# A change to a kernel

A Trainium2 kernel in Tile. Each change is traced through the code before it is run; then its result is given, and at the end why.

## The inputs

From the reference program:

~~~python
kernel_name = 'mk_adaln_d2_jaxref_r8_c41b63'
~~~

The reference program's inputs, by name, type and shape:

~~~text
L0_attn_x: float32 [8, 512, 128]
L0_attn_Wq: float32 [128, 128]
L0_attn_bq: float32 [128]
L0_attn_Aq: float32 [8, 128]
L0_attn_Bq: float32 [128, 8]
L0_attn_Wk: float32 [128, 128]
L0_attn_bk: float32 [128]
L0_attn_Ak: float32 [8, 128]
L0_attn_Bk: float32 [128, 8]
L0_attn_Wv: float32 [128, 128]
L0_attn_bv: float32 [128]
L0_attn_Av: float32 [8, 128]
L0_attn_Bv: float32 [128, 8]
L0_attn_Wo: float32 [128, 128]
L0_attn_bo: float32 [128]
L0_attn_Ao: float32 [8, 128]
L0_attn_Bo: float32 [128, 8]
L0_ffn_w_router: float32 [8, 128]
L0_ffn_W1: float32 [8, 512, 128]
L0_ffn_b1: float32 [8, 512]
L0_ffn_W2: float32 [8, 128, 512]
L0_ffn_b2: float32 [8, 128]
L0_ffn_Ws1: float32 [512, 128]
L0_ffn_bs1: float32 [512]
L0_ffn_Ws2: float32 [128, 512]
L0_ffn_bs2: float32 [128]
L0_c: float32 [8, 128]
L0_wmod: float32 [128, 768]
L1_attn_conv_w: float32 [128, 1, 4]
L1_attn_conv_b: float32 [128]
L1_attn_Win: float32 [128, 80]
L1_attn_b_in: float32 [80]
L1_attn_Wout: float32 [16, 128]
L1_attn_b_out: float32 [128]
L1_attn_A_log: float32 [16]
L1_ffn_dw_kernel: float32 [128, 1, 3]
L1_ffn_dw_bias: float32 [128]
L1_ffn_pw_w: float32 [128, 128]
L1_ffn_pw_b: float32 [128]
L1_ffn_router_w: float32 [8, 128]
L1_ffn_router_b: float32 [8]
L1_ffn_expert_w: float32 [8, 128, 128]
L1_ffn_expert_b: float32 [8, 128]
L1_ffn_out_w: float32 [128, 128]
L1_ffn_out_b: float32 [128]
L1_ffn_norm_w: float32 [128]
L1_ffn_ff_down_w: float32 [32, 128]
L1_ffn_ff_down_b: float32 [32]
L1_ffn_ff_up_w: float32 [128, 32]
L1_ffn_ff_up_b: float32 [128]
L1_c: float32 [8, 128]
L1_wmod: float32 [128, 768]
~~~

## The kernel

This version passes the check below. Parts that the changes do not touch are left out, as marked.

~~~python
import math
from contextlib import ExitStack
import concourse.bass as bass
import concourse.tile as tile
from concourse import mybir
from concourse.masks import make_identity
from concourse._compat import with_exitstack
from concourse.bass import IndirectOffsetOnAxis
FP = mybir.dt.float32
I32 = mybir.dt.int32
U32 = mybir.dt.uint32
AF = mybir.ActivationFunctionType
ALU = mybir.AluOpType
AX = mybir.AxisListType
PSUM = bass.MemoryType.PSUM
B, S, D = 8, 512, 128
P = 128
NC4 = S // P
NT = B * NC4
NE, NF = 8, 4
# ... lines 21 to 28 left out
CAP = tuple(n * S for n in PB)
NBLK = tuple(2 * n * S // BLK + NE - 1 for n in PB)
# ... lines 31 to 34 left out
for _name, _w in (
    ("bq", 1), ("bk", 1), ("bv", 1), ("bo", 1), ("bs2", 1), ("conv_b", 1), ("b_out", 1), ("dw_bias", 1),
    ("pw_b", 1), ("out_b", 1), ("norm_w", 1), ("ff_up_b", 1),
# ... lines 38 to 41 left out
NCOLS = _n
class InOrder:
    def __init__(self, engine, pin):
        self.engine, self.pin = engine, pin
    def __getattr__(self, name):
        call = getattr(self.engine, name)
        return lambda *args, **kwargs: self.pin(call(*args, **kwargs))
@with_exitstack
def tile_adaln_two_blocks(
    ctx: ExitStack,
    tc: tile.TileContext,
    x_in: bass.AP,
    pcols: bass.AP,
    wqkvo: bass.AP,
    lora: bass.AP,
    wmod: bass.AP,
    wrout: bass.AP,
    w1t: bass.AP,
    w2t: bass.AP,
    b2: bass.AP,
    win: bass.AP,
    ssm: bass.AP,
    l1w: bass.AP,
    rb: bass.AP,
    fdt: bass.AP,
    fut: bass.AP,
    fdb: bass.AP,
    out: bass.AP,
):
    nc = tc.nc
    pin = tc.keep_in_program_order
    V, A, G, Q = (InOrder(e, pin) for e in (nc.vector, nc.scalar, nc.gpsimd, nc.sync))
    T = nc.tensor
    const = ctx.enter_context(tc.tile_pool(name="const", bufs=1))
    stat = ctx.enter_context(tc.tile_pool(name="stat", bufs=4))
    def ct(shape, name):
        return const.tile(shape, FP, tag=name, name=name)
    pc = ct([P, NCOLS], "pc")
    Q.dma_start(out=pc, in_=pcols)
    xs = [ct([P, NC4, D], f"x{b}") for b in range(B)]
    def load_x(b):
        Q.dma_start(out=xs[b], in_=x_in[b].rearrange("(c p) d -> p c d", p=P))
    load_x(0)
    ident = ct([P, P], "ident")
    make_identity(nc, ident)
    wrout_sb = ct([P, 2, NE], "wrout_sb")
    b2_sb = ct([NE + 1, D], "b2_sb")
    ws1 = ct([P, NF * P], "ws1")
    ws2 = ct([P, NF, D], "ws2")
    win_sb = ct([P, 80], "win_sb")
    ssm_sb = ct([16, 6 + D], "ssm_sb")
# ... lines 93 to 100 stand in the diff
        c_bs2 = COLS["bs2"][0]
        Q.dma_start(out=b2_sb[NE : NE + 1, :], in_=pcols[:, c_bs2 : c_bs2 + 1].rearrange("p o -> o p"))
        Q.dma_start(out=ws1, in_=w1t[:, NE, :])
        Q.dma_start(out=ws2, in_=w2t[:, NE, :, :])
        Q.dma_start(out=win_sb, in_=win)
        Q.dma_start(out=ssm_sb, in_=ssm)
# ... lines 107 to 114 stand in the diff
    tri = ct([P, NE, NE], "tri")
    V.memset(tri, 0.0)
    for e in range(1, NE):
        V.memset(tri[:, e, 0:e], 1.0)
    ones = ct([P, P], "ones")
    V.memset(ones, 1.0)
    before = ct([P, P], "before")
    V.tensor_tensor_scan(before, ones, ident, 0.0, ALU.mult, ALU.add)
    V.tensor_sub(before, before, ident)
    count = ct([P, NBLK[0]], "count")
    V.tensor_tensor_scan(count, ones[:, 0 : NBLK[0]], ones[:, 0 : NBLK[0]], 0.0, ALU.mult, ALU.add)
    V.tensor_scalar(count, count, -1.0, None, ALU.add)
    mhalf = ct([P, NC4], "mhalf")
    V.memset(mhalf, -0.5)
    heads = ident.rearrange("p (j m d) -> p m j d", j=4, m=4, d=HD)
    mask = ct([P, 4], "mask")
    V.tensor_reduce(mask, heads, AX.XY, ALU.add)
    spare = ct([P, 4], "spare")
    V.tensor_reduce(spare, heads[:, :, :, 0], AX.X, ALU.add)
    zero = ct([P, 1], "zero")
    V.memset(zero, 0.0)
    zeros = ct([P, P], "zeros")
    V.memset(zeros, 0.0)
    mpads = []
    for m in range(4):
        mp = ct([P, NC4, P], f"mpad{m}")
        G.memset(mp, 0.0)
        mpads.append(mp)
    wqk = ct([P, 4, D], "wqk")
    bqs = ct([P, 1], "bqs")
    boe = ct([P, 1], "boe")
    sc_t = ct([P, 16], "silu_c")
    mod0 = ct([P, 6, B], "mod0")
    mod1 = ct([P, 6, B], "mod1")
    ga_rows = ct([P, B, D], "ga_rows")
    gab_rows = ct([P, B, D], "gab_rows")
    sb_rows = ct([P, B, D], "sb_rows")
    cb_rows = ct([P, B, D], "cb_rows")
    def new_stats(name):
        return ct([P, NT, 2], f"mv_{name}"), ct([P, NT], f"rstd_{name}")
    def stats(xap, mv, b):
        for c in range(NC4):
            st = stat.tile([P, 6], FP, tag="bnst", name="bnst")
            V.bn_stats(st, xap[:, c, :])
            V.bn_aggr(mv[:, b * NC4 + c, :], st)
    def modulate(dst, pt, mod, ks, kc, b):
        A.activation(
            dst,
            pt.rearrange("p c t -> p (c t)"),
            AF.Identity,
            bias=mod[:, ks, b : b + 1],
            scale=mod[:, kc, b : b + 1],
        )
    def folded(out, src):
        lead, n = list(src.shape[1:-1]), src.shape[-1]
        flat_n = math.prod(lead)
        names = "abc"[: len(lead)]
        sizes = dict(zip(names, lead))
        while n > 1:
            n //= 2
            if n > 1:
                dst = stat.tile([P, NC4 * NE * n], FP, tag=f"fold{n}", name=f"fold{n}", bufs=1)[:, 0 : flat_n * n]
                dst = dst.rearrange(f"p ({' '.join(names)} n) -> p {' '.join(names)} n", n=n, **sizes)
            else:
                dst = out.unsqueeze(len(lead) + 1)
            cut = (slice(None),) * (1 + len(lead))
            G.tensor_tensor(dst, src[cut + (slice(0, n),)], src[cut + (slice(n, 2 * n),)], ALU.add)
            src = dst
    def ranks(p, pool, on):
        shape = [P, NC4, NE, NE]
        pj = p.unsqueeze(2).to_broadcast(shape)
        pe = p.unsqueeze(3).to_broadcast(shape)
        gt = pool.tile(shape, FP, tag="rk_gt", name="rk_gt", bufs=1)
        eq = pool.tile(shape, FP, tag="rk_eq", name="rk_eq", bufs=1)
        V.tensor_tensor(gt, pj, pe, ALU.is_gt)
        V.tensor_tensor(eq, pj, pe, ALU.is_equal)
        G.tensor_tensor(eq, eq, tri.unsqueeze(1).to_broadcast(shape), ALU.mult)
# ... lines 192 to 198 left out
    def bc8(t):
        return t.unsqueeze(2).to_broadcast([P, NC4, NE])
    def root_begin(r, var, eps, scale=None, on=None):
        on = on or V
        v = stat.tile([P, NC4], FP, tag="var4", name="var4", bufs=8)
# ... lines 204 to 209 left out
    def root_end(r, v, on=None):
        on = on or V
        if on is V:
            q = stat.tile([P, NC4], FP, tag="var4", name="q4", bufs=8)
# ... lines 214 to 224 left out
    g_rows = [dram.tile([NE, S], FP, tag=f"g_rows{b}", name=f"g_rows{b}") for b in range(B)]
    m_rows = [dram.tile([B, D], FP, tag=f"m_rows{k}", name=f"m_rows{k}") for k in range(9)]
    h_chan = [dram.tile([P, S], FP, tag=f"h_chan{b}", name=f"h_chan{b}") for b in range(B)]
# ... lines 228 to 235 left out
    with tc.tile_pool(name="at", bufs=2) as at, tc.tile_pool(name="sc", bufs=4, space=PSUM) as psc, tc.tile_pool(
        name="mx", bufs=2, space=PSUM
    ) as pmx:
# ... lines 239 to 246 left out
        def pair(name):
            return pmx.tile([P, 2, S], FP, tag="mx", name=name)
        def bank(name):
            return psc.tile([P, NC4, P], FP, tag="sc", name=name)
        def flat(ps):
            return ps.rearrange("p c t -> p (c t)")
        def early(shape, name):
            return ate.tile([shape[0], S], FP, tag="es", name=name, bufs=ES)[:, 0 : shape[1]]
        wq_sb = early([P, S], "wq_sb")
        A.dma_start(out=wq_sb, in_=wqkvo.rearrange("p n d -> p (n d)"))
        lora_sb = [early([8, S], f"lora{i}") for i in range(2)]
# ... lines 258 to 260 left out
        for layer in range(2):
            parts = []
            for c0 in range(0, 6 * D, S):
                w = min(S, 6 * D - c0)
                t = early([P, w], f"wmod{layer}")
                Q.dma_start(out=t, in_=wmod[:, layer, c0 : c0 + w])
# ... lines 267 to 272 left out
        def silu_c():
            A.activation(sc_t, col("c0", 0, 16), AF.Silu)
        def modulation(layer, mod):
            pmv = flat(bank("pm0"))
# ... lines 277 to 289 left out
        def clamp(mod, scale):
            for k in (2, 5):
                g = mod[:, k, :]
                mag = stat.tile([P, B], FP, tag="mag", name="mag")
# ... lines 294 to 299 left out
        def low_rank():
            pl = bank("plr")
            for n in range(4):
                q = slice(n * D, (n + 1) * D)
                pin(T.matmul(pl[:, n, :], lhsT=lora_sb[0][:, q], rhs=lora_sb[1][:, q], start=True, stop=True))
            V.scalar_tensor_tensor(
                wqk.rearrange("p n d -> p (n d)"), flat(pl), LORA_SCALE, wq_sb, ALU.mult, ALU.add
            )
            V.tensor_scalar(bqs, col("bq"), QSCALE, None, ALU.mult)
        gab = ct([P, B], "gab")
        def out_bias():
            pe = bank("pe0")
            pin(T.matmul(pe[:, 0, 0:1], lhsT=wqk[:, 3, :], rhs=col("bv"), start=True, stop=True))
            V.tensor_add(boe, pe[:, 0, 0:1], col("bo"))
            V.tensor_scalar(gab, mod0[:, 2, :], boe, None, ALU.mult)
        def mod_rows(src, n):
            pg = bank("prow")
# ... lines 317 to 319 left out
            Q.dma_start(out=m_rows[n], in_=row)
        def mod_rows_in(dst, n):
            Q.dma_start(out=dst, in_=m_rows[n].partition_broadcast(P))
        batch, group, es_of, part_of = {}, {}, {}, {}
        def load_stats(b, c):
            st = stat.tile([P, 6], FP, tag="bnst", name="bnst")
# ... lines 326 to 333 left out
        def keep_busy(n):
            ps = bank("idle")
            for _ in range(n):
                pin(T.matmul(ps[:, 0, :], lhsT=ident, rhs=ident, start=True, stop=True))
        def load_batch(b, step):
            if step == 0:
                xh = ate.tile([P, NC4, D], FP, tag="xh", name="xh")
                for c in range(NC4):
                    i = b * NC4 + c
                    (V if b == 0 else G).tensor_scalar(
                        xh[:, c, :], xs[b][:, c, :], mv1[:, i, 0:1], rs1[:, i : i + 1], ALU.subtract, ALU.mult
                    )
                batch[b] = {"xh": xh}
            elif step == 1:
                G.tensor_tensor(xs[b], xs[b], gab_rows[:, b : b + 1, :].to_broadcast([P, NC4, D]), ALU.add)
            else:
                xh = batch[b].pop("xh")
                pt = bank("ptn")
                for c in range(NC4):
                    pin(T.transpose(pt[:, c, :], xh[:, c, :], ident))
                ht = ate.tile([P, S], FP, tag="ht", name="ht")
                modulate(ht, pt, mod0, 0, 1, b)
                batch[b]["ht"] = ht
        def project_batch(b, step):
            d = batch[b]
            if step == 0:
# ... lines 360 to 362 left out
                d["q"] = ate.tile([P, S], FP, tag="qf", name="qf", bufs=2)
                A.activation(d["q"], ps[:, 0, :], AF.Identity, bias=bqs, scale=QSCALE)
            else:
                d["k"] = ate.tile([P, S], FP, tag="kf", name="kf", bufs=2)
                A.activation(d["k"], d.pop("ps")[:, 1, :], AF.Identity, bias=col("bk"))
        def values(b):
            ht = batch[b]["ht"]
            ps = bank("pv")
# ... lines 371 to 376 left out
            A.copy(
                vaugs[b % 2].rearrange("p c h r -> p (c h) r")[:, :, 0:HD],
                flat(ps).rearrange("p (c d) -> p c d", d=HD),
            )
        def split(g):
            b, m = g // 4, g % 4
            sp = (m + 1) % 4
            qt = ate.tile([P, S], FP, tag="qt", name="qt", bufs=3)
            kt = ate.tile([P, S], FP, tag="kt", name="kt", bufs=3)
            (V if g == 0 else G).tensor_scalar(qt, batch[b]["q"], mask[:, m : m + 1], zero, ALU.mult, ALU.add)
            G.tensor_scalar(kt, batch[b]["k"], mask[:, m : m + 1], spare[:, sp : sp + 1], ALU.mult, ALU.add)
            group[g] = (qt, kt)
        def maxima(u, half):
# ... lines 390 to 404 left out
            mp = mpads[g % 4][:, qc, :].rearrange("p (j r) -> p j r", r=32)
            return lambda: V.tensor_reduce(mp[:, 2 * half : 2 * half + 2, r0], pm, AX.X, ALU.max)
        def maxima_first(u):
# ... lines 408 to 411 left out
            banks = [pm[:, 0, :], pm[:, 1, :], flat(bank("pm")), flat(bank("pm"))]
# ... lines 413 to 419 left out
            mp = mpads[g % 4][:, qc, :].rearrange("p (j r) -> p j r", r=32)
# ... lines 421 to 423 left out
        def max_done(g):
            qt, _ = group[g]
            pt = bank("pmt")
            for c in range(NC4):
                pin(T.transpose(pt[:, c, :], mpads[g % 4][:, c, :], ident))
            V.scalar_tensor_tensor(qt, flat(pt), -1.0, qt, ALU.mult, ALU.add)
        def scores(t, half):
# ... lines 431 to 433 left out
            for i in range(2):
                j = 2 * half + i
                r = 32 * j
                ps = flat(bank("ps"))
# ... lines 438 to 444 left out
        def exps(t, found):
            for j, ps in found:
                es = ate.tile([P, S], FP, tag="es", name="es", bufs=ES)
                A.activation(es, ps, AF.Exp)
                es_of[t, j] = es
        def weigh(g, qc):
            b, m = g // 4, g % 4
            q = slice(P * qc, P * qc + P)
            ps = bank("av")
# ... lines 454 to 467 left out
        def normalise(g):
            b, m = g // 4, g % 4
            part = part_of.pop(g)
            pt = bank("ppt")
# ... lines 472 to 476 left out
            rd = stat.tile([P, NC4, 4], FP, tag="rd", name="rd")
            V.reciprocal(rd, p4[:, :, :, HD])
            o4 = batch[b]["o"].rearrange("p c (j m d) -> p c j m d", j=4, m=4)[:, :, :, m, :]
            V.tensor_tensor(o4, p4[:, :, :, 0:HD], rd.unsqueeze(3).to_broadcast([P, NC4, 4, HD]), ALU.mult)
        def channels_back(b):
            o = batch[b]["o"]
            pt = bank("pot")
            for c in range(NC4):
                pin(T.transpose(pt[:, c, :], o[:, c, :], ident))
            ot = at.tile([P, S], FP, tag="ot", name="ot", bufs=1)
            A.copy(ot, flat(pt))
# ... lines 488 to 490 left out
        def out_proj(b):
            d = batch.pop(b)
            py = bank("py")
# ... lines 494 to 496 left out
        def out_stats(b, c):
            st = stat.tile([P, 6], FP, tag="bnst", name="bnst")
            V.bn_stats(st, xs[b][:, c, :])
            V.bn_aggr(mv2[:, b * NC4 + c, :], st)
        after = {}
# ... lines 502 to 540 left out
        for h in range(2):
            def kept(shape, name, kind=FP):
                return kp.tile(shape, kind, tag=f"{name}{h}", name=f"{name}{h}")
            half[h] = {
                "probs": kept([P, PC[h], NE], "probs"),
                "gate": kept([P, PC[h], NE + 1], "gate"),
# ... lines 547 to 554 left out
                "bias": kept([P, NBLK[h], NF], "bias"),
# ... lines 556 to 558 left out
            G.memset(half[h]["gate"][:, :, NE : NE + 1], 1.0)
        chosen = {}
        def tokens(b, step):
            toks = half[home(b)[0]]["tok"]
            if step == 0:
                r4, m4 = rs2[:, b * NC4 : (b + 1) * NC4], mv2[:, b * NC4 : (b + 1) * NC4, :]
                root_end(r4, root_begin(r4, m4[:, :, 1], 1e-5, on=G), on=G)
                nm = chosen["nm"] = stat.tile([P, NC4], FP, tag="nm", name="nm")
                G.tensor_tensor(nm, m4[:, :, 0], r4, ALU.mult)
                G.tensor_scalar(nm, nm, -1.0, None, ALU.mult)
            elif step <= NC4:
# ... lines 570 to 572 left out
                A.activation(
# ... lines 574 to 576 left out
                    bias=chosen["nm"][:, c : c + 1],
                    scale=rs2[:, b * NC4 + c : b * NC4 + c + 1],
                )
            else:
                tok = toks[b]
                G.tensor_tensor(tok, tok, cb_rows[:, b : b + 1, :].to_broadcast([P, NC4, D]), ALU.mult)
                G.tensor_tensor(tok, tok, sb_rows[:, b : b + 1, :].to_broadcast([P, NC4, D]), ALU.add)
        def turn(b):
            tok = half[home(b)[0]]["tok"][b]
            pt = bank("ptf")
            for c in range(NC4):
                pin(T.transpose(pt[:, c, :], tok[:, c, :], ident))
            hf = fr.tile([P, S], FP, tag="hf", name="hf", bufs=1)
            A.copy(hf, flat(pt))
            Q.dma_start(out=h_chan[b], in_=hf)
            half[home(b)[0]]["hf"] = hf
        def route(b):
            h, j = home(b)
            hh, i4 = half[h], slice(NC4 * j, NC4 * j + NC4)
            pl = bank("pl")
# ... lines 597 to 603 left out
        def choose(b, step):
            h, j = home(b)
            hh, i4 = half[h], slice(NC4 * j, NC4 * j + NC4)
            pr = hh["probs"][:, i4, :]
            if step == 0:
                mx = stat.tile([P, NC4], FP, tag="mx4", name="mx4")
                V.tensor_reduce(mx, pr, AX.X, ALU.max)
                G.tensor_tensor(pr, pr, bc8(mx), ALU.subtract)
            elif step == 1:
                A.activation(pr, pr, AF.Exp)
            elif step == 2:
                sm = stat.tile([P, NC4], FP, tag="sm4", name="sm4")
# ... lines 616 to 620 left out
            else:
# ... lines 622 to 627 left out
                G.tensor_tensor(hh["gate"][:, i4, 0:NE], sel, pr, ALU.mult)
                tmp = fr.tile([P, 2, NC4, NE], FP, tag="tmp", name="tmp")
                G.tensor_tensor(tmp, which, pr.unsqueeze(1).to_broadcast([P, 2, NC4, NE]), ALU.mult)
                folded(hh["gates"][:, :, i4], tmp)
        def place(b, step):
            h, j = home(b)
            hh, i4 = half[h], slice(NC4 * j, NC4 * j + NC4)
            if step == 0:
                sel = chosen[b]
                ps = bank("pcount")
# ... lines 638 to 651 left out
            else:
                inc = chosen.pop("inc")
                tmp = fr.tile([P, 2, NC4, NE], FP, tag="tmp", name="tmp")
                at_e = inc.rearrange("p e c -> p c e").unsqueeze(1).to_broadcast([P, 2, NC4, NE])
# ... lines 656 to 672 left out
        def table(h, step):
# ... lines 674 to 677 left out
            if step == 0:
                own = stat.tile([P, NE], FP, tag="own", name="own")
                V.scalar_tensor_tensor(own, count[:, 0:NE], -float(CAP[h]), hh["next"], ALU.mult, ALU.add)
                cmp = tt(NE * j, "cmp").rearrange("p (e j) -> p e j", j=j)
                steps = stat.tile([P, CAP[0] // BLK], FP, tag="steps", name="steps")[:, 0:j]
                V.tensor_scalar(steps, count[:, 0:j], float(BLK), None, ALU.mult)
                V.tensor_tensor(
                    cmp,
                    own.unsqueeze(2).to_broadcast([P, NE, j]),
                    steps.unsqueeze(1).to_broadcast([P, NE, j]),
                    ALU.is_gt,
                )
                ends = stat.tile([P, NE], FP, tag="ends", name="ends")
                V.tensor_reduce(ends, cmp, AX.X, ALU.add)
                cmp = tt(NE * NE, "cmp").rearrange("p (e j) -> p e j", j=NE)
                V.tensor_tensor(cmp, ends.unsqueeze(1).to_broadcast([P, NE, NE]), tri, ALU.mult)
                ahead = stat.tile([P, NE], FP, tag="ahead", name="ahead")
# ... lines 695 to 699 left out
            elif step == 1:
                cmb = blocks["cmb"] = tt(n * NE, "cmb").rearrange("p (n e) -> p n e", e=NE)
                V.tensor_tensor(
                    cmb,
                    count[:, 0:n].unsqueeze(2).to_broadcast(shape),
                    blocks.pop("ends").unsqueeze(1).to_broadcast(shape),
# ... lines 706 to 710 left out
                V.tensor_copy(hh["of"], of)
                V.tensor_tensor(
                    cmb, of.unsqueeze(2).to_broadcast(shape), count[:, 0:NE].unsqueeze(1).to_broadcast(shape), ALU.is_equal
                )
            elif step == 2:
                wide = tt(n * NE, "wide").rearrange("p (n e) -> p n e", e=NE)
                V.tensor_tensor(wide, blocks["cmb"], hh["shift"].unsqueeze(1).to_broadcast(shape), ALU.mult)
                row0 = tt(n, "of")
                V.tensor_reduce(row0, wide, AX.X, ALU.add)
                V.scalar_tensor_tensor(row0, count[:, 0:n], float(BLK), row0, ALU.mult, ALU.subtract)
                V.tensor_scalar(row0, row0, float(NE * CAP[h] - BLK), None, ALU.min)
                V.tensor_copy(hh["row0"], row0)
            else:
                f = step - 3
                wide = tt(n * NE, "wide").rearrange("p (n e) -> p n e", e=NE)
                b1 = col("b1", 0, NE * NF).rearrange("p (e f) -> p f e", f=NF)
                G.tensor_tensor(wide, blocks["cmb"], b1[:, f : f + 1, :].to_broadcast(shape), ALU.mult)
                folded(hh["bias"][:, :, f], wide)
        def rows_back(h):
# ... lines 730 to 733 left out
            V.tensor_tensor(
                tmp, hh["which"], hh["shift"].unsqueeze(1).unsqueeze(1).to_broadcast(shape), ALU.mult
            )
            yr = stat.tile([P, 2, PC[0]], FP, tag="yr", name="yr", bufs=1)[:, :, 0 : PC[h]]
            V.tensor_reduce(yr, tmp, AX.X, ALU.add)
            V.tensor_tensor(hh["yrows"], yr, hh["xrows"], ALU.add)
        def fill(h, i, n):
            wide = x_rows[h].rearrange("(p r) d -> p (r d)", p=P).rearrange("p (k s) -> p k s", s=P)
            Q.dma_start(out=wide[:, i : i + n, :], in_=zeros.unsqueeze(1).to_broadcast([P, n, P]))
# ... lines 743 to 770 left out
        def when(t, do, *args):
            events.setdefault(t, []).append(lambda: do(*args))
        def lt(shape, name, tag=None, bufs=1):
            return lw.tile(shape, FP, tag=tag or name, name=name, bufs=bufs)
        def b4(b):
            return slice(NC4 * b, NC4 * b + NC4)
        shared, turned = {}, {}
        def routed(h, i):
            def locate(it):
                it["e"], it["r"] = (
                    nc.values_load(
# ... lines 782 to 785 left out
                        skip_runtime_bounds_check_because="held to the last one by a minimum",
# ... lines 787 to 789 left out
            def fetch(it):
# ... lines 791 to 793 left out
                Q.dma_start(out=it["xg"], in_=x_rows[h][bass.ds(it["r"], BLK), :].rearrange("(c p) d -> p c d", p=P))
            def fetch_1(it):
                it["w1"] = fr.tile([P, NF * P], FP, tag="w1b", name="w1b", bufs=3)
                Q.dma_start(out=it["w1"], in_=w1t[:, bass.ds(it["e"], 1), :].rearrange("p o f -> p (o f)"))
            def fetch_2(it):
                it["w2"] = fr.tile([P, NF, D], FP, tag="w2b", name="w2b", bufs=3)
                Q.dma_start(
# ... lines 801 to 803 left out
            def turn_in(it):
                ps = bank("pxt")
# ... lines 806 to 808 left out
                V.tensor_copy(it["x"], flat(ps)[:, 0:BLK])
            def leave(it, py):
                yb = fw.tile([P, 2, D], FP, tag="yb", name="yb", bufs=3)
                A.copy(yb, py[:, 0:2, :])
                Q.dma_start(
                    out=y_rows[h][BLK * i : BLK * (i + 1), :].rearrange("(c p) d -> p c d", p=P), in_=yb
                )
            return {
# ... lines 817 to 823 left out
                "bias": lambda f: half[h]["bias"][:, i, f : f + 1],
            }
        def everyone(b, i):
            h, j = home(b)
            hh = half[h]
            def fetch(it):
                if i == 0:
                    turned[b] = fw.tile([P, S], FP, tag="hl", name="hl", bufs=3)
                    Q.dma_start(out=turned[b], in_=h_chan[b])
                it["w1"], it["w2"] = ws1, ws2
                it["x"] = turned[b][:, BLK * i : BLK * (i + 1)]
            def turn_in(it):
                pg = bank("pgt")
                c0 = NC4 * j + 2 * i
                for c in range(2):
                    pin(T.transpose(pg[0 : NE + 1, c, :], hh["gate"][:, c0 + c, :], ident))
                it["gt"] = fw.tile([NE + 1, BLK], FP, tag="gt", name="gt", bufs=4)
                V.tensor_copy(it["gt"], flat(pg)[0 : NE + 1, 0:BLK])
            def first(it, py):
                for c in range(2):
                    pin(
                        T.matmul(
# ... lines 846 to 850 left out
                            skip_group_check=True,
# ... lines 852 to 857 left out
            it = {
# ... lines 859 to 863 left out
                "bias": lambda f: col("bs1", f),
# ... lines 865 to 868 left out
        def up(it):
# ... lines 870 to 873 left out
            for f in range(NF):
                A.activation(it["hid"][:, f, :], ph[:, f, :], AF.Gelu_apprx_tanh, bias=it["bias"](f))
        def down(it):
            py = bank("pyb")
            it["first"](py)
            for c in range(2):
                for f in range(NF):
                    pin(
                        T.matmul(
# ... lines 883 to 887 left out
                            skip_group_check=("shared" in it),
# ... lines 889 to 905 left out
        def combine(b, step):
# ... lines 907 to 919 left out
            else:
                gathered.pop(b)
                V.tensor_tensor(acc, acc, sb_rows[:, b : b + 1, :].to_broadcast([P, NC4, D]), ALU.mult)
                V.tensor_tensor(xs[b], xs[b], acc, ALU.add)
        def two_stats(b, mv, i):
            for c in (2 * i, 2 * i + 1):
                st = stat.tile([P, 6], FP, tag="bnst", name="bnst")
# ... lines 927 to 929 left out
        def rows_out(src, n):
            pg = bank("prow")
            pin(T.matmul(pg[0:B, 0, :], lhsT=src, rhs=ident, start=True, stop=True))
            row = lt([P, S], "mrow", tag="gt1", bufs=2)[0:B, 0:D]
            A.copy(row, pg[0:B, 0, :])
            Q.dma_start(out=m_rows[n], in_=row)
        def rows_in(dst, n):
            for k, d in enumerate(dst):
                w = B // len(dst)
                Q.dma_start(out=d, in_=m_rows[n][w * k : w * k + w, :].partition_broadcast(P))
        def scaled_rows(k, c, n):
            g = stat.tile([P, B], FP, tag="mag", name="gcol")
            V.tensor_scalar(g, mod1[:, k, :], col(c), None, ALU.mult)
            rows_out(g, n)
        def states_1():
            rep = lt([16, 8, 16], "rep")
            V.tensor_copy(rep, ident[0:16, 0:16].unsqueeze(1).to_broadcast([16, 8, 16]))
            pr = flat(bank("prep"))
            pin(
                T.matmul(
                    pr[:, 0 : 6 + D], lhsT=rep.rearrange("n b m -> n (b m)"), rhs=ssm_sb, start=True, stop=True
                )
            )
            sr = k1["sr"] = lt([P, 6 + D], "sr")
            V.tensor_copy(sr, pr[:, 0 : 6 + D])
            hm = lt([P, 2], "hm")
            V.tensor_reduce(hm, ident.rearrange("p (s h n) -> p h s n", h=2, n=16), AX.XY, ALU.add)
            wop = k1["wop"] = lt([P, 2, D], "wop")
            for h in range(2):
                V.tensor_scalar(wop[:, h, :], sr[:, 6:], hm[:, h : h + 1], None, ALU.mult)
            bias = k1["bias"] = lt([P, 3], "sbias")
            V.tensor_copy(bias[:, 0:1], sr[:, 1:2])
            V.tensor_add(bias[:, 1:3], sr[:, 2:5:2], sr[:, 3:6:2])
            V.tensor_scalar(bias[:, 1:3], bias[:, 1:3], 0.5, None, ALU.mult)
            wip = k1["wip"] = lt([P, 3, 2, 32], "wip")
            V.memset(wip, 0.0)
            for h in range(2):
                c = slice(16 * h, 16 * h + 16)
                V.tensor_copy(wip[:, 0, h, c], win_sb[:, 0:16])
                for k in (1, 2):
                    two = win_sb[:, 32 * k - 16 : 32 * k + 16].rearrange("p (n two) -> p n two", two=2)
                    V.tensor_add(wip[:, k, h, c], two[:, :, 0], two[:, :, 1])
                    V.tensor_scalar(wip[:, k, h, c], wip[:, k, h, c], 0.5, None, ALU.mult)
        def states_2():
            sr = k1["sr"]
            an = k1["an"] = lt([P, 1], "an")
            A.activation(an, sr[:, 0:1], AF.Exp)
            V.tensor_scalar(an, an, -1.0, None, ALU.mult)
            small = k1["small"] = lt([P, 1], "small")
            V.tensor_scalar(small, an, -A_EPS, None, ALU.is_gt)
            large = lt([P, 1], "large")
            V.tensor_scalar(large, small, -1.0, 1.0, ALU.mult, ALU.add)
            asm = k1["asm"] = lt([P, 1], "asm")
            V.tensor_mul(asm, an, small)
            inva = k1["inva"] = lt([P, 1], "inva")
            V.scalar_tensor_tensor(inva, an, large, small, ALU.mult, ALU.add)
            V.reciprocal(inva, inva)
            V.tensor_mul(inva, inva, large)
        def pointwise():
            pwk = k1["pwk"] = lt([P, 3, D], "pwk")
            for t in range(3):
                V.tensor_scalar(pwk[:, t, :], l1w_sb[:, 0, :], col("dw_k", t), None, ALU.mult)
            pp = flat(bank("ppb"))
            pin(T.matmul(pp[:, 0:1], lhsT=l1w_sb[:, 0, :], rhs=col("dw_bias"), start=True, stop=True))
# ... lines 994 to 1001 stand in the diff
        def centre(b, mv, rs, v):
            r = rs[:, b4(b)]
            root_end(r, v)
            nm = stat.tile([P, NC4], FP, tag="nm", name="nm")
            V.scalar_tensor_tensor(nm, mv[:, b4(b), 0], -1.0, r, ALU.mult, ALU.mult)
            xh = lt([P, NC4, D], "xh", bufs=2)
            for c in range(NC4):
                A.activation(
                    xh[:, c, :], xs[b][:, c, :], AF.Identity, bias=nm[:, c : c + 1], scale=r[:, c : c + 1]
                )
            return xh
        def channels(b, xh, ks, kc, lead, tail):
            hq = lt([P, S + 2], "hq", bufs=3)
            if lead:
                G.memset(hq[:, 0:lead], 0.0)
            if tail:
                G.memset(hq[:, lead + S : lead + S + tail], 0.0)
            pt = bank("ptn")
            for c in range(NC4):
                pin(T.transpose(pt[:, c, :], xh[:, c, :], ident))
            modulate(hq[:, lead : lead + S], pt, mod1, ks, kc, b)
            return hq
        GROUPS = ((0, 1, 2, 3), (4, 5), (6, 7))
        def place_in_group(b):
            h = next(h for h, g in enumerate(GROUPS) if b in g)
            j = GROUPS[h].index(b)
            return h, slice(32 * (j // 2), 32 * (j // 2) + 32), j % 2
        def ssm_root(b):
            held["v3", b] = root_begin(rs3[:, b4(b)], mv3[:, b4(b), 1], 1e-5)
        def ssm_centre(b):
            held["xh", b] = centre(b, mv3, rs3, held.pop(("v3", b)))
        def ssm_bias(b):
            G.tensor_tensor(xs[b], xs[b], gab_rows[:, b : b + 1, :].to_broadcast([P, NC4, D]), ALU.add)
        def ssm_channels(b):
            held["hp", b] = channels(b, held.pop(("xh", b)), 0, 1, 1, 1)
        def ssm_conv(b, step):
            hp, n = held["hp", b], S - 1
            if step == 0:
                xc = held["xc", b] = lt([P, S], "xc", bufs=2)
                G.memset(xc[:, n:S], 0.0)
                V.tensor_scalar(xc[:, 0:n], hp[:, 0:n], col("conv_w", 0), col("conv_b"), ALU.mult, ALU.add)
            xc = held["xc", b]
            for k in (2 * step, 2 * step + 1):
                if k > 0:
                    V.scalar_tensor_tensor(
                        xc[:, 0:n], hp[:, k : k + n], col("conv_w", k), xc[:, 0:n], ALU.mult, ALU.add
                    )
            if step == 1:
                held.pop(("hp", b))
        def ssm_project(h, s):
            if s == 0:
                for name in ("dl", "bi", "ci"):
                    held[name] = lt([P, S], name)[0 : 16 * len(GROUPS[h]), :]
            ps = flat(bank("pj"))
# ... lines 1056 to 1067 left out
            A.activation(
                held["dl"][32 * s : 32 * s + 32, :], ps[0:32, :], AF.Identity, bias=k1["bias"][32 * s : 32 * s + 32, 0:1]
# ... lines 1070 to 1072 left out
        def chained(h, name, tag=None):
            held[name] = lt([P, S], name, tag=tag)[0 : 16 * len(GROUPS[h]), :]
# ... lines 1075 to 1077 left out
        def chain_1(h, step):
            if step == 0:
                A.activation(chained(h, "u"), held["dl"], AF.Abs)
            else:
                u = held["u"]
                A.activation(u, u, AF.Exp, scale=-1.0)
                A.activation(u, u, AF.Ln, bias=ones[0 : 16 * len(GROUPS[h]), 0:1])
# ... lines 1085 to 1096 left out
        def chain_3(h, step):
            if step == 0:
                bs = chained(h, "bs", "da")
                V.tensor_scalar(bs, held["ab"], -1.0, of_states(h, "inva"), ALU.add, ALU.mult)
            else:
                bs = held["bs"]
                V.tensor_add(bs, bs, held["ts"])
                V.scalar_tensor_tensor(bs, held["bi"], of_states(h, "bias", 1), bs, ALU.add, ALU.mult)
        def chain_4(h):
            hh, ci = held["u"], held["ci"]
            V.tensor_tensor_scan(hh, held["ab"], held["bs"], 0.0, ALU.mult, ALU.add)
            V.scalar_tensor_tensor(ci, ci, of_states(h, "bias", 2), hh, ALU.add, ALU.mult)
# ... lines 1109 to 1113 left out
        def ssm_out(b):
            _, r, _ = place_in_group(b)
            wo = held.pop(("wo", b))
            py = bank("py1")
# ... lines 1118 to 1124 left out
        x1s, ffn, last = {}, {}, B - 1
# ... lines 1126 to 1131 left out
        def ffn_pointwise(b):
            hq = held.pop(("hq", b))
            pw = flat(bank("pw"))
            for t in range(3):
                pin(T.matmul(pw, lhsT=k1["pwk"][:, t, :], rhs=hq[:, t : t + S], start=(t == 0), stop=(t == 2)))
            x1 = flat(lt([P, NC4, D], "x1", tag="sh", bufs=B))
            if b in GROUPS[0]:
                th = lt([P, S], "th", tag="gt1", bufs=2)
                A.activation(th, pw, AF.Tanh, bias=k1["pwb2"], scale=0.5)
                V.tensor_scalar(x1, pw, k1["pwb"], 0.5, ALU.add, ALU.mult)
                V.scalar_tensor_tensor(x1, th, 1.0, x1, ALU.add, ALU.mult)
            else:
                A.activation(x1, pw, AF.Silu, bias=k1["pwb"])
            G.tensor_tensor(x1, hq[:, 2 : S + 2], x1, ALU.add)
            x1s[b] = x1
        def ffn_logits(b):
            x1 = x1s[b]
            pl = bank("pl1")
# ... lines 1150 to 1155 left out
            lg = stat.tile([P, NC4, NE], FP, tag="prob", name="lg")
            V.tensor_tensor(lg, pl[:, :, 0:NE], rb_sb.unsqueeze(1).to_broadcast([P, NC4, NE]), ALU.add)
            ffn[b] = {"lg": lg}
        def ffn_ranks(b):
            lg = ffn[b]["lg"]
            shape = [P, NC4, NE, NE]
            pj, pe = lg.unsqueeze(2).to_broadcast(shape), lg.unsqueeze(3).to_broadcast(shape)
            gt = ffn[b]["gt"] = lw.tile(shape, FP, tag="rk_gt", name="rk_gt", bufs=2)
            eq = ffn[b]["eq"] = lw.tile(shape, FP, tag="rk_eq", name="rk_eq", bufs=2)
            V.tensor_tensor(eq, pj, pe, ALU.is_equal)
            G.tensor_tensor(eq, eq, tri.unsqueeze(1).to_broadcast(shape), ALU.mult)
            V.tensor_tensor(gt, pj, pe, ALU.is_gt)
        def ffn_chosen(b):
            f = ffn[b]
            lg, gt = f["lg"], f.pop("gt")
            V.tensor_tensor(gt, gt, f.pop("eq"), ALU.add)
            rk = f["rk"] = lt([P, NC4, NE], "rk", bufs=4)
            V.tensor_reduce(rk, gt, AX.X, ALU.add)
            z = f["z"] = lt([P, NC4, NE], "z", bufs=4)
            V.scalar_tensor_tensor(z, rk, 2.0, lg, ALU.is_lt, ALU.mult)
            sm = stat.tile([P, NC4], FP, tag="sm4", name="sm4")
            V.tensor_reduce(sm, z, AX.X, ALU.add)
            V.scalar_tensor_tensor(z, lg, 2.0, bc8(sm), ALU.mult, ALU.subtract)
        def ffn_tanh(b):
            A.activation(ffn[b]["z"], ffn[b]["z"], AF.Tanh, scale=0.5)
        def ffn_gates(b):
            f = ffn[b]
            z, rk = f.pop("z"), f.pop("rk")
            V.tensor_scalar(z, z, 1.0, 0.5, ALU.add, ALU.mult)
            gate = f["gate"] = stat.tile([P, NC4, NE], FP, tag="gate1", name="gate1")
            V.scalar_tensor_tensor(gate, rk, 2.0, z, ALU.is_lt, ALU.mult)
        def ffn_gates_out(b):
            pg = flat(bank("pgt1"))
            for c in range(NC4):
                pin(T.transpose(pg[0:NE, c * P : (c + 1) * P], ffn[b]["gate"][:, c, :], ident))
            gt = lt([NE, S], "gt1", bufs=2)
            A.copy(gt, pg[0:NE, :])
            Q.dma_start(out=g_rows[b], in_=gt)
        def ffn_spread(b, i):
            g = ffn[b].setdefault("g", [])
            gb = er.tile([P, 2, S], FP, tag="gb", name="gb", bufs=5)
            Q.dma_start(out=gb, in_=g_rows[b][2 * i : 2 * i + 2, :].partition_broadcast(P))
            g.append(gb)
        def sums_of(b):
            return 4 if 4 <= b < B - 1 else 1
        def ffn_residual(b):
            f = ffn[b]
            xb = ek.tile([P, S], FP, tag="x1b", name="x1b", bufs=2)
            A.activation(xb, x1s[b], AF.Identity, bias=col("out_b"))
            f["xb"] = xb
        def add_up(b, x, w, start, stop):
            for c in range(NC4):
                pin(
                    T.matmul(
                        ffn[b]["r"][:, c, :],
                        lhsT=x[:, c * P : (c + 1) * P],
                        rhs=w,
                        start=(start and c == 0),
                        stop=stop,
                        skip_group_check=True,
                    )
                )
        def expert_in(b, e):
            pe = flat(bank("pe"))
            pin(T.matmul(pe, lhsT=l1w_sb[:, 2 + e, :], rhs=x1s[b], start=True, stop=True))
# ... lines 1221 to 1226 stand in the diff
            on = G if b < 4 and e % 2 else V
            on.tensor_tensor(t, f.pop(("ye", e)), f["g"][e // 2][:, e % 2, :], ALU.mult)
            n = 1
            while 2 * n <= sums_of(b) and (e + 1) % (2 * n) == 0:
                G.tensor_tensor(t, f.pop(("t", e - n)), t, ALU.add)
                n *= 2
        def sum_begin(b):
            f = ffn[b]
            f["r"] = pair("r").rearrange("p a (c d) -> p (a c) d", d=D)[:, 0:NC4, :]
            add_up(b, f.pop("xb"), ident, True, False)
        def expert_sum(b, e):
            f = ffn[b]
            if ("t", e) in f:
                add_up(b, f.pop(("t", e)), l1w_sb[:, 1, :], False, e == NE - 1)
        def rms_squares(b):
# ... lines 1242 to 1249 stand in the diff
            f = ffn[b]
            f["rr"] = stat.tile([P, NC4], FP, tag="rr4", name="rr4")
            f["v"] = root_begin(f["rr"], f["ss"], 1e-6, 1.0 / D)
        def rms_scale(b):
            f = ffn[b]
            root_end(f["rr"], f["v"])
            h2 = f["h2"] = ek.tile([P, NC4, D], FP, tag="h2", name="h2", bufs=1)
            for c in range(NC4):
                if b == last and c % 2:
                    V.tensor_scalar(h2[:, c, :], f["r"][:, c, :], f["rr"][:, c : c + 1], None, ALU.mult)
                else:
# ... lines 1261 to 1268 stand in the diff
            for c in range(NC4):
                pin(T.transpose(pt[:, c, :], f["h2"][:, c, :], ident))
            f["h2t"] = flat(lt([P, NC4, D], "h2t", tag="sh", bufs=B))
# ... lines 1272 to 1281 stand in the diff
            for c in range(NC4):
                q = slice(c * P, (c + 1) * P)
                pin(
                    T.matmul(
# ... lines 1286 to 1296 stand in the diff
            for cs in (slice(0, 2), slice(2, 4)) if b == last else (slice(0, 4),):
                V.tensor_add(xs[b][:, cs, :], xs[b][:, cs, :], pu[:, cs, :])
                Q.dma_start(out=to[:, cs, :], in_=xs[b][:, cs, :])
        work = [routed(0, i) for i in range(NBLK[0])]
        work += [everyone(b, i) for b in range(PB[0]) for i in range(BLK // P)]
        work += [routed(1, i) for i in range(NBLK[1])]
        work += [everyone(b, i) for b in range(PB[0], B) for i in range(BLK // P)]
        n = len(work)
        for (do, *args), t in zip(steps, (7, 9, 9, 10, 10, 11, 12, *range(13, 30))):
            when(t, do, last, *args)
        for i in range(TABLE):
            when(22 + i, table, 1, i)
        when(21, rows_back, 0)
        when(29, rows_back, 1)
        when(6, rows_out, mod1[:, 2, :], 4)
        when(7, scaled_rows, 2, "b_out", 5)
        when(9, rows_in, [ga_rows], 4)
        when(11, rows_in, [gab_rows], 5)
        when(12, rows_out, mod1[:, 5, :], 6)
        when(13, rows_out, mod0[:, 5, :], 7)
        when(15, rows_in, mpads[0:2], 6)
        when(17, rows_in, [sb_rows], 7)
        when(23, states_1)
        when(26, states_2)
        when(28, pointwise)
        def later(t, us):
            while us > 0:
                us -= 4.0 if t < n else 2.2
                t += 1
            return t
        def chain(h, t, lags):
            steps = ((chain_1, 0), (chain_1, 1), (chain_2, 0), (chain_2, 1), (chain_3, 0), (chain_3, 1), (chain_4,))
            for (do, *args), i in zip(steps, lags):
                when(t + i, do, h, *args)
        out_at = {}
        def lead_in(b, t, lags=None):
            when(t, ssm_out, b)
            for i in range(2):
                when(later(t, 2 * i + 1) if t >= n else t, two_stats, b, mv4, i)
            out_at[b] = t + (lags[-1] if lags else later(t, 36) - t)
            lags = lags or [later(t, us) - t for us in (4, 8, 12, 16, 22, 24, 28, 30, 32, 36)]
            for do, i in zip(
                (
                    ffn_root, ffn_centre, ffn_channels, ffn_pointwise, ffn_logits,
                    ffn_ranks, ffn_chosen, ffn_tanh, ffn_gates, ffn_gates_out,
                ),
                lags,
            ):
                when(t + i, do, b)
        base = [n + NE * b + (3 if b > 5 else 0) for b in range(B)]
        for b in range(B):
            t = base[b]
            for e in range(NE):
                when(t + e, expert_in, b, e)
        for b in range(B):
            t = base[b]
            for e in range(NE):
                when(t + e + 3, expert_gate, b, e)
            when(max(t - 1, n), ffn_residual, b)
            every = sums_of(b)
            lag = 4 if b == last else 5 if every == 1 else 6
            when(t + every - 1 + lag, sum_begin, b)
            for e in range(every - 1, NE, every):
                when(t + e + lag, expert_sum, b, e)
            late = t + NE - 1 + lag
            when(late + 1, rms_squares, b)
            when(late + 2, rms_root, b)
            when(late + (4 if b < last else 3), rms_scale, b)
            when(late + (6 if b < last else 4), rms_turn, b)
        for bs, t in ((range(4), base[5] + NE), (range(4, 7), base[6] + 20), ((7,), base[7] + 16)):
            for b in bs:
                when(t, ff_down, b)
                when(t + 1 + (b - bs[0]), ff_up, b)
        t0 = NBLK[0] + 1
        for k in range(2 * PC[0]):
            when(t0 + (3 * k) // 10, gather, k // 8, k % 8)
        for b, ts in enumerate(
            (
                (36, 37, 38, 39, 40, 41, 47),
                (38, 39, 40, 41, 42, 43, 48),
                (41, 42, 43, 44, 45, 46, 49),
                (42, 43, 44, 45, 46, 47, 50),
                (47, 48, 49, 50, 51, 52, 54),
                (50, 51, 52, 53, 54, 57, 58),
            )
        ):
            for c in range(NC4):
                when(ts[0], combine, b, c)
            when(ts[1], combine, b, NC4)
            for i in range(2):
                when(ts[1], two_stats, b, mv3, i)
            when(ts[2], ssm_root, b)
            when(ts[3], ssm_centre, b)
            when(ts[4], ssm_channels, b)
            for i in range(2):
                when(ts[5], ssm_conv, b, i)
            when(ts[6], ssm_bias, b)
        when(44, ssm_project, 0, 0)
        when(48, ssm_project, 0, 1)
        when(51, out_weights, 0)
        chain(0, 49, (0, 0, 1, 1, 2, 2, 3))
        for b in GROUPS[0]:
            lead_in(b, 53 + b, (1, 1, 2, 3, 5, 5, 6, 6, 7, 8))
        when(59, ssm_project, 1, 0)
        for k in range(2 * PC[1]):
            when(n - 3 + k // 3 if k < 8 else n - 5 + k, gather, PB[0] + k // 8, k % 8)
        when(n + 3, out_weights, 1)
        chain(1, n, (0, 1, 2, 4, 6, 7, 8))
        lead_in(4, n + 9)
        lead_in(5, n + 13)
        for b, t in ((6, n + 6), (7, n + 10)):
            for c in range(NC4):
                when(t + c, combine, b, c)
            when(t + 4, combine, b, NC4)
            for i in range(2):
                when(t + 5 + i, two_stats, b, mv3, i)
                when(t + 12 + i, ssm_conv, b, i)
            when(t + 7, ssm_root, b)
            when(t + 9, ssm_centre, b)
            when(t + 10, ssm_bias, b)
            when(t + 11, ssm_channels, b)
        when(n + 16, out_weights, 2)
        when(n + 24, ssm_project, 2, 0)
        chain(2, n + 25, (0, 1, 2, 3, 5, 6, 7))
        lead_in(6, n + 33)
        lead_in(7, n + 40)
        for b in range(B):
            for i in range(NE // 2):
                when(max(base[b] - 3 + 2 * i, n, out_at[b] + 1), ffn_spread, b, i)
# ... lines 1426 to 1442 left out
        for i in range(n + 1):
# ... lines 1444 to 1451 left out
            if i < n:
                up(work[i])
# ... lines 1454 to 1463 left out
        ek_cm = tc.tile_pool(name="ek", bufs=1, reuse_waits="tile")
        ek = ek_cm.__enter__()
# ... lines 1466 to 1473 left out
def kernel(**inputs):
# ... lines 1475 to 1486 left out
    columns = {
        "bq": q("bq"), "bk": q("bk"), "bv": q("bv"), "bo": q("bo"), "bs2": f("bs2"), "conv_b": s("conv_b"),
        "b_out": s("b_out"), "dw_bias": g("dw_bias"), "pw_b": g("pw_b"), "out_b": g("out_b"),
        "norm_w": g("norm_w"), "ff_up_b": g("ff_up_b"), "b1": f("b1").reshape(NE * NF, P).T,
# ... lines 1491 to 1494 left out
    arrays = {
# ... lines 1496 to 1512 left out
        "fut": g("ff_up_w").T,
        "fdb": g("ff_down_b")[:, None],
# ... lines 1515 to 1521 left out
    args.append(nc.dram_tensor("out_0", (B, S, D), FP, kind="ExternalOutput").ap())
# ... lines 1523 to 1526 left out
~~~

## The check

Each version is built for the chip and then run in the instruction-level simulator with its race detector on. The run must end, and the outputs must be finite and agree with the reference within bounds. A version can fail by a data race, a semaphore race, a deadlock, NaN or inf, wrong values, a read of memory that it has not written, or a refusal by the build. The simulator fills memory that was never written with NaN and refuses most reads of bytes that still belong to an earlier tile. Tile gives a tile its slot at its first write; tiles of one tag take their slots in the order in which the code first writes them, while other ready work may be reordered; a deadlock over slots is found when the kernel is built. The race detector takes semaphore waits and drains, with what follows from them, as order. Queue order serves between TensorE's matmuls and transposes, except in the row-tile case below; on another engine it does not order a compute instruction's write after an earlier compute instruction's read, whatever the distance. It also counts as data races, when nothing orders them, two engines on one PSUM bank and 32-partition quadrant, reads included; two matmuls from different row tiles of one tiling mode into one bank and quadrant; and two Pool instructions in which different Q7 cores both read or both write the same 16 partitions, the cores being counted from each operand's start partition. A wait on an engine's compute instruction covers its earlier compute instructions. Most reads of SBUF or PSUM bytes last written under another tensor's name are refused, padding included.

## Change 1, to the kernel above

~~~diff
--- before.py
+++ after.py
@@ -93,8 +93,8 @@
     l1w_sb = ct([P, 10, D], "l1w_sb")
     rb_sb = ct([P, NE], "rb_sb")
     fdt_sb = ct([P, 32], "fdt_sb")
-    fut_sb = ct([32, D], "fut_sb")
-    fdb_sb = ct([32, 1], "fdb_sb")
+    fut_sb = ct([P, NC4, D], "fut_sb")
+    fdb_sb = ct([P, 1], "fdb_sb")
     def load_later():
         Q.dma_start(out=wrout_sb, in_=wrout)
         Q.dma_start(out=b2_sb[0:NE, :], in_=b2)
@@ -107,8 +107,10 @@
         Q.dma_start(out=l1w_sb, in_=l1w)
         Q.dma_start(out=rb_sb, in_=rb.partition_broadcast(P))
         Q.dma_start(out=fdt_sb, in_=fdt)
-        Q.dma_start(out=fut_sb, in_=fut)
-        Q.dma_start(out=fdb_sb, in_=fdb)
+        for c in range(NC4):
+            g = slice(32 * c, 32 * c + 32)
+            Q.dma_start(out=fut_sb[g, c, :], in_=fut)
+            Q.dma_start(out=fdb_sb[g, :], in_=fdb)
     def col(name, i=0, n=1):
         a = COLS[name][0] + i
         return pc[:, a : a + n]
@@ -133,6 +135,7 @@
     V.tensor_reduce(spare, heads[:, :, :, 0], AX.X, ALU.add)
     zero = ct([P, 1], "zero")
     V.memset(zero, 0.0)
+    G.memset(fut_sb, 0.0)
     zeros = ct([P, P], "zeros")
     V.memset(zeros, 0.0)
     mpads = []
@@ -994,8 +997,9 @@
             pwb = k1["pwb"] = lt([P, 1], "pwb")
             V.tensor_add(pwb, pp[:, 0:1], col("pw_b"))
             pd = bank("pdb")
-            pin(T.matmul(pd[0:32, 0, 0:1], lhsT=fdt_sb, rhs=col("ff_up_b"), start=True, stop=True))
-            V.tensor_tensor(fdb_sb, fdb_sb, pd[0:32, 0, 0:1], ALU.subtract)
+            for c in range(NC4):
+                pin(T.matmul(pd[32 * c : 32 * c + 32, 0, 0:1], lhsT=fdt_sb, rhs=col("ff_up_b"), start=True, stop=True))
+            V.tensor_tensor(fdb_sb, fdb_sb, pd[:, 0, 0:1], ALU.subtract)
             pwb2 = k1["pwb2"] = lt([P, 1], "pwb2")
             V.tensor_scalar(pwb2, pwb, 0.5, None, ALU.mult)
         held = {}
@@ -1221,6 +1225,8 @@
             ye = ek.tile([P, S], FP, tag="ye", name="ye", bufs=5)
             A.activation(ye, pe, AF.Silu, bias=col("eb", e))
             ffn[b]["ye", e] = ye
+            if (b, e) == (last, NE - 1):
+                A.activation(stat.tile([P, 1], FP, tag="tb", name="tb"), zero, AF.Gelu)
         def expert_gate(b, e):
             f = ffn[b]
             t = f["t", e] = er.tile([P, S], FP, tag="t", name="t", bufs=5)
@@ -1242,8 +1248,6 @@
             f = ffn[b]
             f["ss"] = stat.tile([P, NC4], FP, tag="ss4", name="ss4")
             sq = ek.tile([P, D], FP, tag="sq", name="sq", bufs=1)
-            if b == last:
-                A.activation(sq[:, 0:1], zero, AF.Gelu)
             for c in range(NC4):
                 A.activation(sq, f["r"][:, c, :], AF.Square, accum_out=f["ss"][:, c : c + 1])
         def rms_root(b):
@@ -1261,8 +1265,6 @@
                     A.activation(h2[:, c, :], f["r"][:, c, :], AF.Copy, scale=f["rr"][:, c : c + 1])
             f["diag"] = ek.tile([P, D], FP, tag="diag", name="diag", bufs=4)
             G.tensor_scalar(f["diag"], ident, mod1[:, 5, b : b + 1], None, ALU.mult)
-            f["up"] = ek.tile([32, D], FP, tag="futg", name="futg", bufs=4)
-            G.tensor_tensor(f["up"], fut_sb, mpads[b // 4][0:32, b % 4, :], ALU.mult)
         def rms_turn(b):
             f = ffn[b]
             pt = bank("ph2")
@@ -1272,10 +1274,17 @@
             A.activation(f["h2t"], flat(pt), AF.Identity, scale=col("norm_w"), bias=col("ff_up_b"))
         def ff_down(b):
             f = ffn[b]
-            pf = flat(bank("pf"))
-            pin(T.matmul(pf[0:32, :], lhsT=fdt_sb, rhs=f["h2t"], start=True, stop=True))
-            f["ff"] = ek.tile([32, S], FP, tag="ff", name="ff", bufs=4)
-            A.activation(f["ff"], pf[0:32, :], AF.Gelu, bias=fdb_sb)
+            pf = bank("pf")[:, 0, :]
+            for c in range(NC4):
+                q = slice(c * P, (c + 1) * P)
+                pin(T.matmul(pf[32 * c : 32 * c + 32, :], lhsT=fdt_sb, rhs=f["h2t"][:, q], start=True, stop=True))
+            f["ff"] = ek.tile([P, P], FP, tag="ff", name="ff", bufs=4)
+            A.activation(f["ff"], pf, AF.Gelu, bias=fdb_sb)
+        def ff_weights(b):
+            f = ffn[b]
+            f["up"] = ek.tile([P, NC4, D], FP, tag="futg", name="futg", bufs=3)
+            gate = mpads[b // 4][:, b % 4 : b % 4 + 1, :].to_broadcast([P, NC4, D])
+            (V if b == last else G).tensor_tensor(f["up"], fut_sb, gate, ALU.mult)
         def ff_up(b):
             f = ffn[b]
             pu = bank("pu")
@@ -1286,13 +1295,7 @@
                         pu[:, c, :], lhsT=f["h2t"][:, q], rhs=f["diag"], start=(c == 0), stop=False, skip_group_check=True
                     )
                 )
-            for c in range(NC4):
-                q = slice(c * P, (c + 1) * P)
-                pin(
-                    T.matmul(
-                        pu[:, c, :], lhsT=f["ff"][:, q], rhs=f["up"], start=False, stop=True, skip_group_check=True
-                    )
-                )
+            pin(T.matmul(flat(pu), lhsT=f["ff"], rhs=flat(f["up"]), start=False, stop=True, skip_group_check=True))
             to = out[b].rearrange("(c p) d -> p c d", p=P)
             for cs in (slice(0, 2), slice(2, 4)) if b == last else (slice(0, 4),):
                 V.tensor_add(xs[b][:, cs, :], xs[b][:, cs, :], pu[:, cs, :])
@@ -1363,9 +1366,10 @@
             when(late + 2, rms_root, b)
             when(late + (4 if b < last else 3), rms_scale, b)
             when(late + (6 if b < last else 4), rms_turn, b)
-        for bs, t in ((range(4), base[5] + NE), (range(4, 7), base[6] + 20), ((7,), base[7] + 16)):
+        for bs, t in (((last,), base[last] + 16), (range(4), base[5] + NE), (range(4, last), base[last] + 13)):
             for b in bs:
                 when(t, ff_down, b)
+                when(t + (-2 if b == last else b - bs[0]), ff_weights, b)
                 when(t + 1 + (b - bs[0]), ff_up, b)
         t0 = NBLK[0] + 1
         for k in range(2 * PC[0]):
~~~

### Trace

1. The hunks in order.
 - Constants: `fut_sb` goes from `[32, D]` to `[P, NC4, D]`, and `fdb_sb` from `[32, 1]` to `[P, 1]`.
 - `load_later`: four DMAs put `fut` at partitions 32c, block c, and four put `fdb` at partitions 32c.
 - `G.memset(fut_sb, 0.0)` is added after `zero`.
 - `pointwise`: four column-placed matmuls write `pd`, and the subtraction covers 128 partitions.
 - `expert_in`: a one-column Gelu into stat tag `tb` at (7, 7). The same warm-up leaves `rms_squares`.
 - `rms_scale` loses `f["up"]`, and the new `ff_weights` makes it (tag `futg`, `[P, 4, D]`, 3 slots, V for batch 7).
 - `ff_down` writes four quadrants of one bank, and `ff` becomes `[P, P]`.
 - `ff_up`: one 512-column matmul replaces four.
 - Schedule: the last batch is listed first, batches 4 to 6 move to base[7]+13, and `ff_weights` is scheduled.

2. Constants and memset. Could the memset follow the loads and erase them? `load_later` is only defined at its place. The lines between its body and `G.memset(fut_sb, 0.0)` are printed and contain no call, so the call comes later. The memset is therefore first in program order, and Tile makes the overlapping DMAs wait for it. For c=0, 1, 3 the destinations are `fut_sb[0:32,0,:]`, `[32:64,1,:]` and `[96:128,3,:]`, each `[32,128]` like `fut`. The other blocks stay zero rather than NaN. The four `fdb` loads cover partitions 0 to 127. Initialization closes here.

3. `pointwise`. Each matmul has K=128 and M=32, with output partitions starting at 0, 32, 64 and 96. The Trainium skill's TensorE page allows column-tile starts 0/32/64/96, with the output start naming the column tile. Does each `start=True` clear its predecessor's data? The PSUM page says a first matmul clears bits, not data, over the bank × written quadrants, and each matmul here has its own quadrant. All use the same full row span, so they are not different row tiles. V then reads `pd[:, 0, 0:1]`, with all 128 partitions written. `fdb_sb` is updated in place with one PSUM input, which is legal.

4. The warm-up. `stat.tile([P, 1], tag="tb")` is written once and never read, and `zero` was initialized at setup. Nothing waits for it. In `rms_squares`, `sq` is now first written by Square, which writes all 128 columns, so the removed one-column write supplied no needed value.

5. `ff_down`. `pf = bank("pf")[:, 0, :]` is `[128,128]`. Trip c=0 writes `pf[0:32,:]` from `h2t[:,0:128]`, c=1 writes `pf[32:64,:]` from 128:256, and c=3 writes `pf[96:128,:]` from 384:512. Every byte that the activation reads is written. `ff[32c+r, t]` is hidden unit r of token 128c+t, and `fdb_sb[32c+r]` is bias r. The bias agrees in every quadrant.

6. `ff_weights`. Are gate rows present outside the old `[0:32]`? `rows_in` receives `mpads[0:2]`, and each destination is loaded from `m_rows[n][4k:4k+4,:].partition_broadcast(P)`. So all 128 partitions hold the four gate rows. `mpads[b // 4][:, b % 4 : b % 4 + 1, :]` selects the same batch as before. All operands start at partition 0 and are in SBUF, so both G and V may take them and no Pool core crosses another's partitions.

7. `ff_up`. The diagonal matmuls start only at c=0. That clears the whole bank's bits on all four quadrants; c=1 to 3 then overwrite their own columns, so all 512 bits are set. The new matmul has K=128, M=128, N=512, filling exactly one bank, and adds. For column c·128+d it gives Σ ff[k,t]·fut_sb[k,c,d]·gate[d]. Zero blocks leave only k=32c..32c+31, which is token chunk c. Could the mixed chunks leak into each other? The off-block terms are finite times zero, so the result matches the old four products.

8. Times, relative to n. base[3]=24, base[4]=32, base[5]=40, base[6]=51, base[7]=59.
 - Batches 0 to 3: `ff_down` at 48; weights at 48, 49, 50, 51; `ff_up` at 49, 50, 51, 52.
 - Batches 4 to 6: `ff_down` at 72; weights at 72, 73, 74; `ff_up` at 73, 74, 75.
 - Batch 7: weights at 73, `ff_down` at 75, `ff_up` at 76.
 Inputs: batch 3 has late=24+7+5=36, so its turn is at 42. Batch 6 has late=64, turn at 70. Batch 7 has late=70, scale at 73, turn at 74. Each `h2t` and `diag` precedes its use. The last event is at 76, as before.

9. `futg`, three slots. First writes: 0, 1, 2 take three slots; 3 at t=51 reuses 0's, whose reader `ff_up(0)` was issued at 49. Then 4 at t=72 reuses 1's, and at t=73 the listing order gives batch 7 before 5, so 7 takes 2's slot and 5 takes 3's; those readers ended by 52. Batch 6 at t=74 needs 4's slot, and `ff_up(4)` is issued at 73. No writer waits for a reader behind it.

10. Is there a cycle through `diag`, which has four slots? `rms_scale(4)` is at late 45+4=49 and is appended before `ff_up(0)` at 49. Its G write waits for `ff_up(0)`, which frees diag 0. That reader needs `up(0)`, formerly made early and now made by G in `ff_weights(0)` at 48, ahead of the stalled G instruction. PE work between includes `sum_begin(5)` and `expert_sum(5,3)`, both at 40+3+6=49; the latter uses `t` combined at 46, also before the stall. The PE can reach `ff_up(0)`, so this suspicion closes. diag 5, 6 and 7 reuse 1, 2 and 3 at 57, 68 and 73, long after 52.

11. `ff`, four slots: 0 to 3 at 48, 4 to 6 at 72, and 7 at 75 reuses 3's, read at 52. `bank` tiles are written by the in-order PE and emptied by A or V. At 75 the PE runs `ff_down(7)` then `ff_up(6)`, whose weights were made at 74. V's `ff_weights(7)` at 73 needs only mpads, `fut_sb` and an old slot, so V's later residual adds still proceed.

12. Space. `fut_sb` adds 1536 bytes per partition, and `tb` is tiny. In `ek`, `futg` goes from 2048 to 6144 and `ff` from 8192 to 2048, net −2048. The `ek` phase shrinks. In the attention phase only the constants and `tb` grow; `ES` and several pools are left out, so that total cannot be formed.

13. Weighing. No fault follows from the printed lines. The riskiest new access is G's `up(0)` ahead of the diag slot wait, closed by `when(t + (-2 if b == last else b - bs[0]), ff_weights, b)`, which puts it at 48 before `rms_scale(4)` at 49. The block-diagonal sum closes on the zeroed `fut_sb`. The remaining doubt is the unseen space total of the attention phase. The forecast is a pass.

Verdict before the run: it passes the check (chance of passing: 84 in 100).

### Result

The version passed the check. It also gave the right result on a Trainium2 chip.

## Why change 1 passed

A near version failed with a data race:

~~~text
PsumBankConflict: PSUM bank conflict (core 0): PE WRITE(pu_12391) and the earlier PE WRITE(pu_12391) both use PSUM bank 2, partitions 0-31, and nothing orders them: the earlier instruction is PE instruction #4980 and engine PE is only synchronized with PE instructions through #4959. PSUM collision: two Tensor Engine matmuls from different row tiles (stationary operands at SBUF partitions 0 and 32, tiling mode 32x128) write the same PSUM bank quadrant (partitions 0-127 and 0-127) without ordering. The PE array runs different row tiles of one tiling mode concurrently; on trn2 this is NRT error 1004 (PSUM_COLLISION) at 4 or more fp32 columns per matmul and silently wrong sums at 1-2 columns.
[cut]
~~~

From that version to this one (the hunks that bear on the fault; 3 others are left out):

~~~diff
--- before.py
+++ after.py
@@ -94,5 +94,5 @@
     rb_sb = ct([P, NE], "rb_sb")
     fdt_sb = ct([P, 32], "fdt_sb")
-    fut_sb = ct([P, D], "fut_sb")
+    fut_sb = ct([P, NC4, D], "fut_sb")
     fdb_sb = ct([P, 1], "fdb_sb")
     def load_later():
@@ -108,7 +108,8 @@
         Q.dma_start(out=rb_sb, in_=rb.partition_broadcast(P))
         Q.dma_start(out=fdt_sb, in_=fdt)
-        for j in range(4):
-            Q.dma_start(out=fut_sb[32 * j : 32 * j + 32, :], in_=fut)
-            Q.dma_start(out=fdb_sb[32 * j : 32 * j + 32, :], in_=fdb)
+        for c in range(NC4):
+            g = slice(32 * c, 32 * c + 32)
+            Q.dma_start(out=fut_sb[g, c, :], in_=fut)
+            Q.dma_start(out=fdb_sb[g, :], in_=fdb)
     def col(name, i=0, n=1):
         a = COLS[name][0] + i
@@ -135,4 +136,5 @@
     zero = ct([P, 1], "zero")
     V.memset(zero, 0.0)
+    G.memset(fut_sb, 0.0)
     zeros = ct([P, P], "zeros")
     V.memset(zeros, 0.0)
@@ -1276,14 +1276,19 @@
             f = ffn[b]
             pf = bank("pf")[:, 0, :]
-            for j in range(NC4):
-                q = slice(j * P, (j + 1) * P)
-                pin(T.matmul(pf[32 * j : 32 * j + 32, :], lhsT=fdt_sb, rhs=f["h2t"][:, q], start=True, stop=True))
+            for c in range(NC4):
+                q = slice(c * P, (c + 1) * P)
+                pin(T.matmul(pf[32 * c : 32 * c + 32, :], lhsT=fdt_sb, rhs=f["h2t"][:, q], start=True, stop=True))
             f["ff"] = ek.tile([P, P], FP, tag="ff", name="ff", bufs=4)
             A.activation(f["ff"], pf, AF.Gelu, bias=fdb_sb)
+        def ff_weights(b):
+            f = ffn[b]
+            f["up"] = ek.tile([P, NC4, D], FP, tag="futg", name="futg", bufs=3)
+            gate = mpads[b // 4][:, b % 4 : b % 4 + 1, :].to_broadcast([P, NC4, D])
+            (V if b == last else G).tensor_tensor(f["up"], fut_sb, gate, ALU.mult)
         def ff_up(b):
             f = ffn[b]
             pu = bank("pu")
             for c in range(NC4):
-                q, g = slice(c * P, (c + 1) * P), slice(32 * c, 32 * c + 32)
+                q = slice(c * P, (c + 1) * P)
                 pin(
                     T.matmul(
@@ -1291,9 +1296,5 @@
                     )
                 )
-                pin(
-                    T.matmul(
-                        pu[:, c, :], lhsT=f["ff"][g, :], rhs=f["up"][g, :], start=False, stop=True, skip_group_check=True
-                    )
-                )
+            pin(T.matmul(flat(pu), lhsT=f["ff"], rhs=flat(f["up"]), start=False, stop=True, skip_group_check=True))
             to = out[b].rearrange("(c p) d -> p c d", p=P)
             for cs in (slice(0, 2), slice(2, 4)) if b == last else (slice(0, 4),):
~~~

The place most easily broken is the second product of `ff_up`, because `ff` now holds each token chunk's hidden units in its own 32 partitions. The near version multiplied quadrant by quadrant: `lhsT=f["ff"][g, :], rhs=f["up"][g, :]`, with `g` starting at partition 32c. Those are different row tiles, all writing `pu`, one PSUM bank over all 128 partitions. The message names stationary operands at partitions 0 and 32, tiling mode 32x128, unordered. The rule is in the message and on the PSUM page: different row tiles may not write one bank at once, and PE queue order does not serve there.

This version issues one matmul, `pin(T.matmul(flat(pu), lhsT=f["ff"], rhs=flat(f["up"]), ...))`, with K=128 from partition 0, so no row tiles exist in `ff_up`. What lets K=128 give the right sums is the block layout: `G.memset(fut_sb, 0.0)` and `Q.dma_start(out=fut_sb[g, c, :], in_=fut)` leave chunk c's weights only in block c, so other chunks contribute finite values times zero. The four diagonal matmuls, with `first_mm` only at c == 0, precede and have set the bits of all 512 columns, so the product adds. The matmuls in `ff_down` share the full row span and `fdt_sb`, and each takes its own columns of `h2t` and its own output quadrant, which makes them column tiles, allowed in one bank.

The trace in hindsight. The forecast was right. Step 7 decided the sums (one K=128 matmul, zero blocks), and step 3 separated column tiles from row tiles; step 7 did not itself raise the row-tile hazard that the near version met. The result settles step 12's open doubt about the attention phase's space, and agrees with step 10, which had closed the suspected cycle through `diag`. Steps 9 to 11 rest partly on left-out lines for the order in which the events of one time are issued; step 12 says its pools are left out.

To carry over. When a PE output is split over 32-partition quadrants and then used as a stationary operand, check whether the next matmuls take it in row slices into one PSUM bank; a single full-K matmul against zero-padded block weights avoids row tiles, provided the padding is really written.
